# A change to a kernel

A Trainium2 kernel in raw Bass. Each change is traced through the code before it is run; then its result is given, and at the end why.

## The inputs

From the reference program:

~~~python
kernel_name = 'mk_prb_d1_jaxref_r8_1b20d5'
~~~

The reference program's inputs, by name, type and shape:

~~~text
L0_attn_hidden_states: float32 [1, 1024, 512]
L0_attn_q_weight: float32 [512, 512]
L0_attn_q_scale: float32 [512]
L0_attn_k_weight: float32 [128, 512]
L0_attn_k_scale: float32 [128]
L0_attn_v_weight: float32 [128, 512]
L0_attn_v_scale: float32 [128]
L0_attn_o_weight: float32 [512, 512]
L0_attn_o_scale: float32 [512]
L0_ffn_gate_t: int32 [1792, 512]
L0_ffn_up_t: int32 [1792, 512]
L0_ffn_down_t: int32 [512, 1792]
L0_ffn_gate_s: float32 [1792]
L0_ffn_up_s: float32 [1792]
L0_ffn_down_s: float32 [512]
~~~

## The kernel

This version passes the check below. Parts that the changes do not touch are left out, as marked.

~~~python
from contextlib import ExitStack
import concourse.bass as bass
from concourse import mybir
F32 = mybir.dt.float32
F16 = mybir.dt.float16
I32 = mybir.dt.int32
U8 = mybir.dt.uint8
ALU = mybir.AluOpType
ACT = mybir.ActivationFunctionType
AX = mybir.AxisListType
P = 128
D = 16
EPS = 1e-5
SMALL = 1e-8
HUGE = 1e6
VTOP = 16384.0
TINY = 1e-30
TOP = 3e38
EXPONENT = 0x7F800000
POW_MIN, POW_MAX = 2.0 ** -126, 2.0 ** 126
Q_GAIN = 16.0
LIFT = 16384.0
def layer_kernel(nc, x, wq, wk, wv, wo, wq_rows, wk_rows, wv_rows, wo_rows, sq, sk, sv, so, gate, up, down, sg, su, sd, out,
                 q_scratch, k_scratch, o_scratch, r_scratch):
    T, H = x.shape
    HC = H // P
    TT = T // P
    HALF = T // 2
    NH, NKV = wq.shape[1] // D, wk.shape[1] // D
    KV = NKV * D
    REP = NH // NKV
    FT = gate.shape[0]
    QT = NH * D // P
    HPT = P // D
    TERMS = 3
    KROWS = TERMS * D
    SROWS = KROWS + 2
    HI = P // 2
    UNITS = REP * HALF // P
    NQKV = (NH + 2 * NKV) * D
    SCALE = float(D) ** -0.5
    NG = NKV
    NP = NG // 2
    STEPS = 2 * TT
    FU = 2 * FT
    assert KV == P and HC * P == H and QT * P == NH * D and TT % 4 == 0
    K_, V_ = "k", "v"
    PROJ = [K_, 0, V_] + list(range(1, QT))
# ... lines 49 to 58 left out
    def steps_of(order):
        return [(step[0], int(step[1:])) for step in order.split()]
    pe_order, dve_order, act_order = steps_of(pe_order), steps_of(dve_order), steps_of(act_order)
    T_AT = [n for kind, n in pe_order[:pe_order.index(("T", 0))] if kind == "F"][-1]
    NORM_GROUPS = [(0, 4), (4, 8)]
    SIGNS = [n for kind, n in act_order if kind == "N"]
    SUM_AT = [n for kind, n in pe_order[pe_order.index(("S", 1)):] if kind == "A"][0]
    assert T_AT % 2 == 0 and len(PROJ) == 6
    assert pe_order.index(("T", 0)) > pe_order.index(("A", UNITS - 1))
    assert [n for kind, n in pe_order if kind in "FU"] == list(range(FU))
    assert dve_order.index(("A", SUM_AT - 1)) < dve_order.index(("S", 1)) < dve_order.index(("A", SUM_AT))
    assert [n for kind, n in dve_order if kind == "F"] == list(range(FU))
    for order in (pe_order, dve_order):
        assert [n for kind, n in order if kind == "A"] == list(range(2 * UNITS))
    assert [n for kind, n in act_order if kind == "F"] == list(range(FU))
    VY = PROJ.index(V_) % 2
    WF_BUFS = 4
    NORM = [(t, 0, T) for t in range(QT - 1)] + [(QT - 1, 0, HALF), (QT - 1, HALF, HALF)]
    NU = len(NORM)
    O_INVERT, O_NORM, O_SPLIT = [15, 19, 23, 27], [18, 22, 26, 29], [19, 23, 27, 30]
    FILL = 4
    FILLS = [(i, f, part) for i in range(FILL) for f in range(FT) for part in range(2)]
    D_OUT = [20, 24, 28]
    tail = "O0 C0 O1 O2 C1 C2 O3 D4 D5 O4 O5 D6 O6 O7 D7"
    assert tail.split()[-2:] == [f"O{TT - 1}", f"D{TT - 1}"]
    tail = [(step[0], int(step[1:])) for step in tail.split()]
    T_STEP = 1
    BLOCK = TT * REP
    ROUND = [0, 2, 1, 3]
    def key_tile(r, j):
        return (j + (TT // 2) * (r >= REP // 2)) % TT
    def entry(j, i):
        e = j * REP + i
        e += j > T_STEP
        return e
    def score_bank(e):
        return 4 + e % 3
    T_ENTRY = (T_STEP + 1) * REP
    assert (BLOCK + 1) % 3 == 0
    LATE_SCORES = [4, 5, 6, 3]
    LATE_T = 2
    FILL_BANKS = [0, 1]
    O_BANK = [2, 3, 0, 1]
    LATE = (NG - 1) * STEPS
    def bank_of(gp, s, i):
        if gp * 2 * STEPS + s >= LATE:
            return LATE_SCORES[i]
        return score_bank(entry(s % TT, i))
    def exps_before(e):
        return e - 2 if e - 3 < T_ENTRY else max(e - 3, T_ENTRY)
    def at(gp, s):
        gp = gp + s // (2 * STEPS)
        s = s % (2 * STEPS)
        return gp, s // STEPS, s % STEPS // TT, s % TT
    with ExitStack() as ctx:
        def sb(name, shape, dt):
            return ctx.enter_context(nc.sbuf_tensor(name, shape, dt))
        def sem(name):
            return ctx.enter_context(nc.semaphore(name))
        ps = ctx.enter_context(nc.psum_tensor("ps", [P, 8, 512], F32))
        def bank_pair(r):
            return ps[:, 2 * r:2 * r + 2, :].rearrange("p b n -> p (b n)")
        ident = sb("ident", [P, P], F32)
# ... lines 122 to 171 left out
        qst = sb("qst", [P, 2, 2, REP, HALF], F16)
        natural = qst[:, :, :, :, :].rearrange("p a b h n -> p (a b h n)").bitcast(F32)[:, 0:(QT + 2) * H]
        natural = natural.rearrange("p (t c) -> p t c", c=H)
        kA = sb("kA", [P, 2, HALF], F16)
        kB = sb("kB", [P, 2, HALF], F16)
# ... lines 177 to 190 left out
        nmx = sb("nmx", [P, 2, UNITS], F32)
# ... lines 192 to 259 left out
        q_loaded = [[sem(f"q_loaded{a}{b}") for b in range(2)] for a in range(2)]
        kA_loaded = [sem(f"kA_loaded{a}") for a in range(2)]
        kB_loaded = [sem(f"kB_loaded{a}") for a in range(2)]
        shift_loaded = [[sem(f"shift_loaded{a}{b}") for b in range(2)] for a in range(2)]
        rows_ready = sem("rows_ready")
        rows_free = sem("rows_free")
        maxT_ready = sem("maxT_ready")
        max_taken = sem("max_taken")
        shift_step = sem("shift_step")
        shift_ready = sem("shift_ready")
        scores_ready = sem("scores_ready")
        scores_free = sem("scores_free")
# ... lines 272 to 287 left out
        ff_ready = sem("ff_ready")
# ... lines 289 to 292 left out
        def normalize_io(eng, u):
            t, c0, n = NORM[u]
            for hf in range((c0 + n) // HALF):
                eng.wait_ge(osb_free[hf], 16 * (2 * t + 3))
            heads = o_scratch.rearrange("(h z d) n -> h z d n", z=2, d=D)[t * HPT:(t + 1) * HPT]
            eng.dma_start(rsum[:, u, 0:n // D],
                          heads[:, 1, 0, c0:c0 + n].rearrange("h (b n) -> h b n", b=D)).then_inc(sums_loaded[u], 16)
            if t >= 2:
                eng.wait_ge(o_split, t - 1)
            eng.dma_start(y[:, t % 2, c0:c0 + n], heads[:, 0, :, c0:c0 + n]).then_inc(num_loaded[u], 16)
            eng.wait_ge(rsum_ready, u + 1)
            rec = r_scratch[t * HPT:(t + 1) * HPT, c0:c0 + n]
            eng.dma_start(rec.rearrange("h (b n) -> h b n", b=D), rsum[:, u, 0:n // D]).then_inc(rsum_stored[u], 16)
            eng.wait_ge(rsum_stored[u], 16)
            if t >= 1:
                eng.wait_ge(normed, t)
            eng.dma_start(ga[:, c0:c0 + n], rec.unsqueeze(1).to_broadcast([HPT, D, n])).then_inc(rec_loaded[u], 16)
        def rescale(n):
            return k_down[:, 0:1] if PROJ[n] == K_ else q_up[:, PROJ[n]:PROJ[n] + 1]
# ... lines 312 to 314 left out
        def _(sp):
            def load_queries(g, par, hf):
                src = q_scratch[bass.ds(g * REP, REP), :, :, hf * HALF:(hf + 1) * HALF]
                for low in (0, HI):
                    sp.dma_start(qst[low:low + KROWS, par, hf],
                                 src.rearrange("h t d n -> (t d) h n")).then_inc(q_loaded[par][hf], 16)
            def load_keys(buf, loaded, g, par):
                src = k_scratch[bass.ds(g, 1)].rearrange("g t d n -> (g t d) n")
                for b in range(2):
                    sp.dma_start(buf[b * HI:b * HI + KROWS, par, :],
                                 src[:, b * HALF:(b + 1) * HALF]).then_inc(loaded[par], 16)
            def load_shift(v, par, hf):
                sp.wait_ge(shift_ready, v + 1)
                for low in (0, HI):
                    for part in range(2):
                        row = low + KROWS + part
                        dst = qst[row:row + 1, par, hf].rearrange("p h n -> p (h n)")
                        sp.dma_start(dst, shp[:, hf, part, :]).then_inc(shift_loaded[par][hf], 16)
            def load_weights(w_, c0, loaded):
                sp.dma_start(wt[:, :, c0:c0 + w_.shape[1]], w_.rearrange("(c p) o -> p c o", p=P)).then_inc(loaded, 16)
# ... lines 335 to 380 left out
            def half_ended(gp, s, last):
# ... lines 382 to 384 left out
                if not last:
                    sp.wait_ge(scores_ready, (v + 1) * REP * TT)
                    load_queries(g + 2, par, hf)
                    if hf == 0:
                        sp.wait_ge(rows_ready, (g + 1) * 2 * UNITS)
                        load_keys(kA, kA_loaded, g + 2, par)
                    else:
                        load_keys(kB, kB_loaded, g + 2, par)
                if not last or par == 0:
                    load_shift(v + 2, 1 - par, hf)
                sp.wait_ge(pv_free, v + 3)
                sp.dma_start(o_scratch[bass.ds(g * (REP * 2 * D), REP * 2 * D), hf * HALF:(hf + 1) * HALF],
                             osb[:, hf, :]).then_inc(osb_free[hf], 16)
            load_shift(1, 0, 1)
            for gp in range(NP - 1):
                for s in range(TT, 2 * STEPS + 1, TT):
                    half_ended(gp, s, False)
            for s in range(TT, 2 * STEPS + 1, TT):
                half_ended(NP - 1, s, True)
                if s >= STEPS + TT:
# ... lines 405 to 411 left out
        def _(pool):
            def add_residual(i):
                to = ffn[i]
                if i == TT - 1:
                    to = att[:, i % 2, :]
                    pool.wait_ge(att_ready, 2 * i + 2)
                else:
                    pool.wait_ge(ff_ready, i + 1)
                pool.wait_ge(res_loaded[i % 3], 16 * (i // 3 + 1))
                nc.gpsimd.tensor_tensor(to, to, res[:, i % 3, :], ALU.add).then_inc(res_added, 1)
            def load_ffn(f):
                pool.dma_start(wf[:, f % WF_BUFS, 0, :], gate[f]).then_inc(wf_loaded[f % WF_BUFS], 16)
                pool.dma_start(wf[:, f % WF_BUFS, 1, :], up[f]).then_inc(wf_loaded[f % WF_BUFS], 16)
            nc.gpsimd.memset(ident[:, :], 0.0).then_inc(pool_step, 1)
            pool.wait_ge(pool_step, 1)
            nc.gpsimd.affine_select(out=ident[:, :], in_=ident[:, :], compare_op=ALU.not_equal, fill=1.0, base=0,
                                    pattern=[[-1, P]], channel_multiplier=1).then_inc(consts_ready, 1)
# ... lines 429 to 446 left out
            def hidden_low(w):
                f, hf = w // 2, w % 2
                pool.wait_ge(hhi_ready, w + 1)
                nc.gpsimd.tensor_tensor(hlo[:, f, hf * HALF:(hf + 1) * HALF], hb[:, w % 2, :],
                                        hhi[:, f, hf * HALF:(hf + 1) * HALF], ALU.subtract).then_inc(hlo_ready, 1)
            def split_max(v, hf):
                pool.wait_ge(max_taken, v + 1)
                nc.gpsimd.tensor_tensor(shp[:, hf, 0, :], mxs[:, :], ones[0:UNITS, :], ALU.mult).then_inc(shift_step, 1)
                pool.wait_ge(shift_step, v + 1)
                nc.gpsimd.tensor_tensor(shp[:, hf, 1, :], mxs[:, :], shp[:, hf, 0, :], ALU.subtract).then_inc(shift_ready, 1)
            for w in range(FU):
# ... lines 458 to 460 left out
                if hf == 0 and 1 <= f <= FT - WF_BUFS:
                    pool.wait_ge(up_ready, w)
                    load_ffn(f + WF_BUFS - 1)
                if w == FU - 1:
                    pool.wait_ge(vext_ready, 1)
                    nc.gpsimd.tensor_copy(vcur[:, 0, :, :], vext[:, :, 0, :]).then_inc(vcur_ready, 1)
                hidden_low(w)
            pool.dma_start(wd[:, :, :], down.rearrange("(f p) h -> p f h", p=P)).then_inc(wd_loaded, 16)
            def next_values(g, par):
                pool.wait_ge(probs_free, 2 + STEPS * g)
                nc.gpsimd.tensor_copy(vcur[:, 1 - par, :, :],
                                      vext[:, :, bass.ds(g + 1, 1), :].rearrange("p k g d -> p k (g d)")).then_inc(vcur_ready, 1)
            for gp in range(NP - 1):
                for par in range(2):
                    split_max(gp * 4 + par * 2 + 1, 1)
                    next_values(gp * 2 + par, par)
                    split_max(gp * 4 + par * 2 + 2, 0)
            split_max(2 * NG - 3, 1)
            next_values(NG - 2, 0)
            split_max(2 * NG - 2, 0)
            normalize_io(pool, 0)
            split_max(2 * NG - 1, 1)
            for u in range(1, QT - 1):
                normalize_io(pool, u)
            for i in range(TT):
                if i >= 3:
                    pool.wait_ge(res_added, i - 2)
                pool.dma_start(res[:, i % 3, :], x_v[i]).then_inc(res_loaded[i % 3], 16)
                if i >= 2:
                    add_residual(i - 2)
# ... lines 491 to 493 left out
        def _(act):
# ... lines 495 to 500 left out
            def xhi_copy(i):
                act.wait_ge(xT_ready, i + 1)
                nc.scalar.copy(xhi[:, :, i * P:(i + 1) * P],
                               ps[:, i % 4, :].rearrange("p (c n) -> p c n", c=HC)).then_inc(xhi_ready, 1)
            weights = [(wk_loaded, NH * D, KV), (wq_loaded, 0, NH * D), (wv_loaded, NH * D + KV, KV)]
            def hidden_high(n):
                f, hf = n // 2, n % 2
                act.wait_ge(h_ready, n + 1)
                nc.scalar.copy(hhi[:, f, hf * HALF:(hf + 1) * HALF], hb[:, n % 2, :]).then_inc(hhi_ready, 1)
            def take_max(v, bank):
                act.wait_ge(maxT_ready, v + 1)
                act.wait_ge(shift_ready, v)
                nc.scalar.activation(mxs[:, :], ps[0:UNITS, bank, 0:P], ACT.Copy, scale=1.0 / LIFT).then_inc(max_taken, 1)
            splits = 0
            for kind, n in act_order:
# ... lines 516 to 557 left out
                elif kind == "X":
                    splits += 1
                    act.wait_ge(guarded, 2 * n + 2)
                    act.wait_ge(out_factors_ready, 1 if PROJ[n] == K_ else 2)
                    if splits > 2:
                        act.wait_ge(parts_stored[(splits - 1) % 2], 16 * TERMS * ((splits - 1) // 2))
# ... lines 564 to 579 left out
            gam_reg = [[act.alloc_register(f"gam_reg{par}{r}") for r in range(REP)] for par in range(2)]
            def load_scale(g, par, r):
                act.reg_load(gam_reg[par][r], gam_words[0:1, bass.ds(g * REP + r, 1)])
            def exps(gp, s, last):
                gp_, par, hf, j = at(gp, s)
                step = gp * (2 * STEPS) + s
                if j == T_STEP + 1 and not (last and s >= STEPS + TT):
                    take_max(gp * 4 + s // TT + 1, LATE_T if step >= LATE else score_bank(T_ENTRY))
                act.wait_ge(probs_free, step + 1)
                for i, r in enumerate(ROUND):
                    act.wait_ge(scores_ready, step * REP + i + 1)
                    nc.scalar.activation(probs[:, s % 2, r, :], ps[:, bank_of(gp, s, i), :], ACT.Exp,
                                         scale=gam_reg[par][r]).then_inc(scores_free, 1)
                if hf == 1 and j >= TT - REP and not (last and par == 1):
                    load_scale(gp_ * 2 + par + 1, 1 - par, j - (TT - REP))
            def take_output(gp, s):
                _, par, hf, _ = at(gp, s - 1)
                v = gp * 4 + s // TT - 1
                act.wait_ge(probs_free, (v + 1) * TT + 2)
                act.wait_ge(osb_free[hf], 16 * (gp * 2 + par + 1))
                nc.scalar.copy(osb[:, hf, :], ps[:, 7, :]).then_inc(pv_free, 1)
            def o_high(u):
                t, c0, n = NORM[u]
                act.wait_ge(normed, u + 1)
                nc.scalar.copy(oparts[:, t, 0, c0:c0 + n], y[:, t % 2, c0:c0 + n]).then_inc(o_hi, 1)
# ... lines 605 to 626 left out
        def _(dve):
# ... lines 628 to 631 left out
            def ln_result(ins):
                nonlocal ln
                ln += 1
                ins.then_inc(ln_step, 1)
                dve.wait_ge(ln_step, ln)
            def x_stats(i):
                dve.wait_ge(x_loaded[i], 16)
                ln_result(nc.vector.bn_stats(stats[:, i % 2, :], xin[:, i, :]))
                nc.vector.bn_aggr(mv[:, i, :], stats[:, i % 2, :]).then_inc(stats_ready, 1)
            def half_variance(b):
                of = slice(*NORM_GROUPS[b])
                dve.wait_ge(stats_ready, NORM_GROUPS[b][1])
                ln_result(nc.vector.tensor_scalar(half_var[:, of], mv[:, of, 1], EPS, -0.5, ALU.add, ALU.mult))
            def inverse_std(b):
                of = slice(*NORM_GROUPS[b])
                dve.wait_ge(std_ready, b + 1)
                ln_result(nc.vector.reciprocal(rstd[:, of], std[:, of]))
                ln_result(nc.vector.tensor_tensor(newton[:, of], rstd[:, of], rstd[:, of], ALU.mult))
                ln_result(nc.vector.tensor_tensor(newton[:, of], newton[:, of], half_var[:, of], ALU.mult))
                ln_result(nc.vector.scalar_tensor_tensor(out=rstd[:, of], in0=newton[:, of], scalar=1.5, in1=rstd[:, of],
                                                         op0=ALU.add, op1=ALU.mult))
            def normalize(i):
                if i >= 4:
                    dve.wait_ge(xT_ready, i - 3)
                nc.vector.tensor_scalar(xn[:, i % 4, :], xin[:, i, :], mv[:, i, 0:1], rstd[:, i:i + 1],
                                        ALU.subtract, ALU.mult).then_inc(xn_ready, 1)
            def x_low(i):
                dve.wait_ge(xhi_ready, i + 1)
                nc.vector.tensor_tensor(xlo[:, :, i * P:(i + 1) * P],
                                        ps[:, i % 4, :].rearrange("p (c n) -> p c n", c=HC),
                                        xhi[:, :, i * P:(i + 1) * P], ALU.subtract).then_inc(xlo_ready, 1)
            steps = 0
            def step(ins):
                nonlocal steps
                steps += 1
                ins.then_inc(factor_step, 1)
                dve.wait_ge(factor_step, steps)
# ... lines 669 to 684 left out
            def guard(v_, n_):
                nonlocal guards
                mask, repl, less = gb[:, 0:n_], ga[:, 0:n_], gr[:, 0:n_]
                nc.vector.tensor_scalar(less, v_, HUGE, -HUGE, ALU.min, ALU.max).then_inc(guard_step, 1)
                nc.vector.tensor_scalar(mask, v_, 0.0, 0.0, ALU.mult, ALU.not_equal).then_inc(guard_step, 1)
                dve.wait_ge(guard_step, guards + 1)
                nc.vector.scalar_tensor_tensor(out=repl, in0=v_, scalar=0.0, in1=less, op0=ALU.max,
                                               op1=ALU.min).then_inc(guard_step, 1)
                guards += 3
                dve.wait_ge(guard_step, guards)
                return nc.vector.copy_predicated(v_, mask, repl)
            def row_max(n, hf, idx):
                dve.wait_ge(rows_ready, n + 1)
                nc.vector.tensor_reduce(nmx[:, hf, idx:idx + 1], bank_pair(idx % 2), AX.X, ALU.max,
                                        negate=True).then_inc(rows_free, 1)
            splits = 0
            for kind, n in dve_order:
# ... lines 702 to 778 left out
                elif kind == "G":
                    dve.wait_ge(guarded, 2 * n + 1)
                    guard(y[:, n % 2, HALF:T], HALF).then_inc(guarded, 1)
                elif kind == "X":
                    splits += 1
# ... lines 784 to 803 left out
                    step(nc.vector.tensor_scalar(vg[:, 2:3], vg[:, 1:2], TINY, 1.0 / VTOP, ALU.max, ALU.mult))
                    nc.vector.reciprocal(vg[:, 3:4], vg[:, 2:3]).then_inc(vscale_ready, 1)
                elif kind == "A":
                    row_max(n, n // UNITS, n % UNITS)
            def step_rows(gp, s, last):
                gp_, par, hf, j = at(gp, s)
                with_rows = not (last and (par == 1 or s == 2 * STEPS))
                ga_ = gp_ * 2 + par + 1
                if with_rows:
                    row_max(ga_ * (2 * UNITS) + hf * UNITS + 2 * j, hf, 2 * j)
                    row_max(ga_ * (2 * UNITS) + hf * UNITS + 2 * j + 1, hf, 2 * j + 1)
            def invert(u):
                dve.wait_ge(sums_loaded[u], 16)
                n = NORM[u][2] // D
                nc.vector.reciprocal(rsum[:, u, 0:n], rsum[:, u, 0:n]).then_inc(rsum_ready, 1)
            def normalize_output(u):
                t, c0, n = NORM[u]
                dve.wait_ge(num_loaded[u], 16)
                dve.wait_ge(rec_loaded[u], 16)
                nc.vector.tensor_tensor(y[:, t % 2, c0:c0 + n], y[:, t % 2, c0:c0 + n], ga[:, c0:c0 + n],
                                        ALU.mult).then_inc(normed, 1)
            def o_low(u):
                t, c0, n = NORM[u]
                dve.wait_ge(o_hi, u + 1)
                nc.vector.tensor_tensor(oparts[:, t, 1, c0:c0 + n], y[:, t % 2, c0:c0 + n], oparts[:, t, 0, c0:c0 + n],
                                        ALU.subtract).then_inc(o_split, 1)
            def down_out(i):
                if i < FILL:
                    dve.wait_ge(down_strips_ready, 4 * (i + 1))
                else:
                    dve.wait_ge(down_ready, i - FILL + 1)
                bank = FILL_BANKS[i % 2] if i < FILL else i
                nc.vector.tensor_tensor(ffn[i], ps[:, bank, :], dsb[:, :], ALU.mult).then_inc(ff_ready, 1)
            def rows_out(i):
                dve.wait_ge(oproj_ready, i + 1)
                if i >= 2:
                    dve.wait_ge(out_ready, i - 1)
                nc.vector.tensor_tensor(att[:, i % 2, :], ps[:, O_BANK[i % FILL], :], sob[:, :], ALU.mult).then_inc(att_ready, 1)
                dve.wait_ge(att_ready, 2 * i + 1)
                guard(att[:, i % 2, :], H).then_inc(att_ready, 1)
                if i < TT - 1:
                    dve.wait_ge(att_ready, 2 * i + 2)
                    sum_out(i)
            def sum_out(i):
                dve.wait_ge(res_added, i + 1)
                dve.wait_ge(ff_ready, i + 1)
                nc.vector.tensor_tensor(ffn[i], ffn[i], att[:, i % 2, :], ALU.add).then_inc(out_ready, 1)
            step_rows(0, 0, False)
            for gp in range(NP - 1):
                for s in range(1, 2 * STEPS + 1):
                    step_rows(gp, s, False)
            for s in range(1, 2 * STEPS):
                step_rows(NP - 1, s, True)
                if s in O_INVERT:
                    invert(O_INVERT.index(s))
                if s in O_NORM:
                    normalize_output(O_NORM.index(s))
                if s in O_SPLIT:
                    o_low(O_SPLIT.index(s))
                if s in D_OUT:
                    down_out(D_OUT.index(s))
            down_out(FILL - 1)
            for kind, i in tail:
                if kind == "C":
                    (invert, normalize_output, o_low)[i](NU - 1)
                elif kind == "D":
                    down_out(i)
# ... lines 871 to 875 left out
        def _(pe):
            pe.wait_ge(consts_ready, 1)
            def transpose_x(i):
                pe.wait_ge(xn_ready, i + 1)
                if i >= 4:
                    pe.wait_ge(xlo_ready, i - 3)
                for c in range(HC):
                    mm = nc.tensor.transpose(ps[:, i % 4, c * P:(c + 1) * P], xn[:, i % 4, c * P:(c + 1) * P], ident[:, :])
                mm.then_inc(xT_ready, 1)
            def spread_gain(stage):
                if stage == 0:
                    pe.wait_ge(gain_ready, 1)
                    nc.tensor.transpose(ps[0:1, 6, 0:P], gain[:, 0:1], ident[:, :]).then_inc(gainT_ready, 1)
                else:
                    pe.wait_ge(gmax_ready, 1)
                    pe.wait_ge(consts_ready, 2)
                    nc.tensor.matmul(ps[:, 6, P:P + 1], ones[0:1, :], gain[0:1, 1:2], start=True,
                                     stop=True).then_inc(gspread_ready, 1)
            def sum_magnitudes(part):
                if part == 0:
                    pe.wait_ge(consts_ready, 2)
                    pe.wait_ge(diag_v_ready, 1)
                    mm = nc.tensor.matmul(ps[:, 7, KV:2 * KV], ones[:, :], vdiag[:, :], start=True, stop=True)
                else:
                    pe.wait_ge(diag_o_ready, HC)
                    pe.wait_ge(rows_free, SUM_AT + 1)
                    mm = nc.tensor.matmul(ps[:, 2 * (SUM_AT % 2), :], ones[:, :], ga[:, 0:H], start=True, stop=True)
                mm.then_inc(sums_ready, 1)
# ... lines 904 to 961 left out
            def half_rows(par, hf, idx, b):
                head, qt = idx // (HALF // P), idx % (HALF // P)
                low = b * HI
                return nc.tensor.matmul(ps[:, 2 * (idx % 2) + b, :],
                                        qst[low:low + KROWS, par, hf, head, qt * P:(qt + 1) * P],
                                        kA[low:low + KROWS, par, :], start=True, stop=True)
            def rows(n, par, hf, idx):
                pe.wait_ge(rows_free, n + 1)
                half_rows(par, hf, idx, 0)
                half_rows(par, hf, idx, 1).then_inc(rows_ready, 1)
            def transpose_max(v, hf, bank):
                pe.wait_ge(rows_free, 2 + (v + 1) * UNITS)
                nc.tensor.transpose(ps[0:UNITS, bank, 0:P], nmx[:, hf, :], ident[:, :]).then_inc(maxT_ready, 1)
            for kind, n in pe_order:
# ... lines 976 to 990 left out
                elif kind == "A":
                    if n == 0:
                        pe.wait_ge(y_ready, len(PROJ))
                        pe.wait_ge(kA_loaded[0], 32)
                    if n % UNITS == 0:
                        pe.wait_ge(q_loaded[0][n // UNITS], 32)
                    if n == SUM_AT:
                        pe.wait_ge(factors_ready, 3)
                    rows(n, 0, n // UNITS, n % UNITS)
                elif kind == "T":
                    pe.wait_ge(h_ready, T_AT)
                    transpose_max(0, 0, 6)
            def down_strips(i, f, part):
                if f == 0 and part == 0:
                    if i == 0:
                        pe.wait_ge(wd_loaded, 16)
                        pe.wait_ge(rows_free, 2 + NG * 2 * UNITS)
                    elif i >= 2:
                        pe.wait_ge(ff_ready, i - 1)
                for c in range(P // 32):
                    lo = i * P + c * 32
                    mm = nc.tensor.matmul(ps[32 * c:32 * c + 32, FILL_BANKS[i % 2], :], (hhi, hlo)[part][:, f, lo:lo + 32],
                                          wd[:, f, :], start=(f == 0 and part == 0),
                                          stop=(f == FT - 1 and part == 1))
                    if f == FT - 1 and part == 1:
                        mm.then_inc(down_strips_ready, 1)
            def down_proj(i, f, part):
                if f == 0 and part == 0:
                    if i < 7:
                        pe.wait_ge(scores_free, 3 + NG * STEPS * REP)
                    else:
                        pe.wait_ge(pv_free, 2 + 2 * NG)
                mm = nc.tensor.matmul(ps[:, i, :], (hhi, hlo)[part][:, f, i * P:(i + 1) * P], wd[:, f, :],
                                      start=(f == 0 and part == 0), stop=(f == FT - 1 and part == 1))
                if f == FT - 1 and part == 1:
                    mm.then_inc(down_ready, 1)
            def scores(gp, s, last, opening=False):
                gp_, par, hf, j = at(gp, s)
                step = gp * (2 * STEPS) + s
                block_ = gp * 4 + s // TT
                if j == 0:
                    pe.wait_ge(q_loaded[par][hf], 32 * (gp_ + 1))
                    pe.wait_ge(shift_loaded[par][hf], 64 * (gp_ + 1))
                    if hf == 0:
                        pe.wait_ge(kB_loaded[par], 32 * (gp_ + 1))
                with_rows = not (last and par == 1)
                if with_rows and j == 0:
                    pe.wait_ge(q_loaded[1 - par][hf], 32 * (gp_ + par + 1))
                    if hf == 0:
                        pe.wait_ge(kA_loaded[1 - par], 32 * (gp_ + par + 1))
                if not with_rows:
                    fill = list(range(len(FILLS) * (s - STEPS) // STEPS, len(FILLS) * (s - STEPS + 1) // STEPS))
                transposes = not (last and s >= STEPS + TT)
                for i, r in enumerate(ROUND):
                    kt = key_tile(r, j)
                    half = kt // (TT // 2)
                    low = half * HI
                    e = entry(j, i)
                    if step >= LATE:
                        if LATE_SCORES[i] == 3:
                            pe.wait_ge(rows_free, 2 + NG * 2 * UNITS)
                        pe.wait_ge(scores_free, 3 + (step - 1) * REP + min(i + 1 + (step == LATE), REP))
                    else:
                        pe.wait_ge(scores_free, block_ * BLOCK + exps_before(e) + 3)
                        if e - 3 == T_ENTRY and transposes:
                            pe.wait_ge(max_taken, block_ + 2)
                    if opening and i == 2:
                        pe.wait_ge(h_ready, FU)
                    nc.tensor.matmul(ps[:, bank_of(gp, s, i), :],
                                     kB[low:low + SROWS, par, kt % (TT // 2) * P:(kt % (TT // 2) + 1) * P],
                                     qst[low:low + SROWS, par, hf, r, :], start=True, stop=True).then_inc(scores_ready, 1)
                    idx = 2 * j + i // 2
                    if with_rows and i < REP - 1:
                        if i % 2 == 0:
                            pe.wait_ge(rows_free, (gp_ * 2 + par + 1) * (2 * UNITS) + hf * UNITS + idx + 1)
                        mm = half_rows(1 - par, hf, idx, 1 - half)
                        if i % 2 == 1:
                            mm.then_inc(rows_ready, 1)
                        if i == REP - 2:
                            half_rows(1 - par, hf, idx, half).then_inc(rows_ready, 1)
                    if i % 2 == 1 and with_rows and not opening:
                        times_values(gp, s - 1, i // 2, 2)
                    elif i == REP - 1 and not with_rows:
                        times_values(gp, s - 1, 0, 1)
                        for n in fill:
                            down_strips(*FILLS[n])
                if j == T_STEP and transposes and step < LATE:
                    pe.wait_ge(scores_free, block_ * BLOCK + exps_before(T_ENTRY) + 3)
                    transpose_max(block_ + 1, 1 - hf, score_bank(T_ENTRY))
                elif j == T_STEP and transposes:
                    transpose_max(block_ + 1, 1 - hf, LATE_T)
            def times_values(gp, s, part, cut):
                gp_, par, hf, j = at(gp, s)
                step_ = gp * (2 * STEPS) + s
                if part == 0:
                    if j == 0:
                        pe.wait_ge(pv_free, gp * 4 + s // TT + 2)
                        if hf == 0:
                            pe.wait_ge(vcur_ready, gp * 2 + par + 1)
                    pe.wait_ge(scores_free, 3 + (step_ + 1) * REP)
                of = slice(part * (HALF // cut), (part + 1) * (HALF // cut))
                for r in range(REP):
                    mm = nc.tensor.matmul(ps[32 * r:32 * r + 32, 7, of], vcur[:, par, key_tile(r, j), :],
                                          probs[:, s % 2, r, of], start=(j == 0 and part == 0),
                                          stop=(j == TT - 1 and part == cut - 1))
                if part == cut - 1:
                    mm.then_inc(probs_free, 1)
            pe.wait_ge(h_ready, FU - 1)
            pe.wait_ge(kones_ready, 2)
            scores(0, 0, False, opening=True)
            for gp in range(NP - 1):
                for s in range(2 * STEPS):
                    scores(gp, s + 1, False)
            for s in range(2 * STEPS - 1):
                scores(NP - 1, s + 1, True)
            times_values(NP - 1, 2 * STEPS - 1, 0, 1)
            def out_proj(i):
                pe.wait_ge(sign_wo_ready, 1)
                pe.wait_ge(o_split, NU if i >= TT // 2 else NU - 1)
                if i < FILL:
                    if O_BANK[i] == LATE_T:
                        pe.wait_ge(max_taken, 2 * NG)
                    elif O_BANK[i] in FILL_BANKS:
                        pe.wait_ge(ff_ready, FILL - 1 + O_BANK[i])
                    else:
                        pe.wait_ge(scores_free, 3 + NG * STEPS * REP)
                else:
                    pe.wait_ge(att_ready, 2 * (i - FILL) + 1)
                for t in range(QT):
                    for part in range(2):
                        mm = nc.tensor.matmul(ps[:, O_BANK[i % FILL], :], oparts[:, t, part, i * P:(i + 1) * P], sgno[:, t, :],
                                              start=(t == 0 and part == 0), stop=(t == QT - 1 and part == 1))
                mm.then_inc(oproj_ready, 1)
            for kind, i in tail:
                if kind == "O":
# ... lines 1126 to 1130 left out
_INS = ["x", "wq", "wk", "wv", "wo", "wq_rows", "wk_rows", "wv_rows", "wo_rows", "sq", "sk", "sv", "so", "gate", "up", "down", "sg", "su", "sd"]
def kernel(L0_attn_hidden_states, L0_attn_q_weight, L0_attn_q_scale, L0_attn_k_weight, L0_attn_k_scale,
# ... lines 1133 to 1137 left out
    _, T, H = L0_attn_hidden_states.shape
    FT = L0_ffn_gate_t.shape[0] // P
    def columns(v):
        return np.ascontiguousarray(np.asarray(v).reshape(-1, P).T)
    def tiles(w):
        w = np.asarray(w).reshape(FT, P, H // P, P)
        return np.ascontiguousarray(w.transpose(0, 3, 2, 1)).reshape(FT, P, H)
    def turned(w):
        return np.ascontiguousarray(np.asarray(w).T)
    def rows(w):
        return np.ascontiguousarray(np.asarray(w))
    def row(v):
        return np.ascontiguousarray(np.asarray(v).reshape(1, -1))
# ... lines 1151 to 1161 left out
    NH = arrays["wq"].shape[1] // D
    NKV = arrays["wk"].shape[1] // D
    nc = bacc.Bacc("TRN2", target_bir_lowering=False, num_devices=1)
    args = [nc.dram_tensor(n, arrays[n].shape, mybir.dt.from_np(arrays[n].dtype), kind="ExternalInput").ap() for n in _INS]
    args.append(nc.dram_tensor("out", (T, H), F32, kind="ExternalOutput").ap())
    args.append(nc.dram_tensor("q_scratch", (NH, 3, D, T), F16, kind="Internal").ap())
    args.append(nc.dram_tensor("k_scratch", (NKV, 3, D, T), F16, kind="Internal").ap())
    args.append(nc.dram_tensor("o_scratch", (NH * 2 * D, T), F32, kind="Internal").ap())
    args.append(nc.dram_tensor("r_scratch", (NH, T), F32, kind="Internal").ap())
# ... lines 1171 to 1174 left out
~~~

## The check

Each version is built for the chip and then run in the instruction-level simulator with its race detector on. The run must end, and the outputs must be finite and agree with the reference within bounds. A version can fail by a data race, a semaphore race, a deadlock, NaN or inf, wrong values, a read of memory that it has not written, or a refusal by the build. The simulator fills memory that was never written with NaN and refuses most reads of bytes that still belong to an earlier tile.

## Change 1, to the kernel above

~~~diff
--- before.py
+++ after.py
@@ -78,7 +78,7 @@
     O_INVERT, O_NORM, O_SPLIT = [15, 19, 23, 27], [18, 22, 26, 29], [19, 23, 27, 30]
     FILL = 4
     FILLS = [(i, f, part) for i in range(FILL) for f in range(FT) for part in range(2)]
-    D_OUT = [20, 24, 28]
+    D_OUT = [21, 25, 29]
     tail = "O0 C0 O1 O2 C1 C2 O3 D4 D5 O4 O5 D6 O6 O7 D7"
     assert tail.split()[-2:] == [f"O{TT - 1}", f"D{TT - 1}"]
     tail = [(step[0], int(step[1:])) for step in tail.split()]
@@ -96,10 +96,20 @@
     T_ENTRY = (T_STEP + 1) * REP
     assert (BLOCK + 1) % 3 == 0
     LATE_SCORES = [4, 5, 6, 3]
-    LATE_T = 2
-    FILL_BANKS = [0, 1]
-    O_BANK = [2, 3, 0, 1]
-    LATE = (NG - 1) * STEPS
+    LATE_T = 0
+    LATE_T_STEP = 4
+    FILL_BANKS = [2, 1]
+    O_BANK = [0, 3, 2, 1]
+    LATE = (NG - 1) * STEPS - 5
+    ROWS_END = LATE + (2 * NG * UNITS - 2 * UNITS - 2 * LATE)
+    QUOTAS = [3] * 8 + [2] * 2 + [7] * 8 + [10, 9, 9]
+    assert LATE % TT > T_STEP and ROWS_END - 1 == (2 * NG - 2) * TT + LATE_T_STEP
+    assert LATE + len(QUOTAS) == NG * STEPS and sum(QUOTAS) == len(FILLS) and sum(QUOTAS[:ROWS_END - LATE]) == 2 * FT
+    def t_step(block_):
+        return LATE_T_STEP if block_ == 2 * NG - 2 else T_STEP
+    def fills_of(step):
+        done = sum(QUOTAS[:step - LATE])
+        return FILLS[done:done + QUOTAS[step - LATE]]
     def bank_of(gp, s, i):
         if gp * 2 * STEPS + s >= LATE:
             return LATE_SCORES[i]
@@ -390,11 +400,13 @@
                         load_keys(kA, kA_loaded, g + 2, par)
                     else:
                         load_keys(kB, kB_loaded, g + 2, par)
-                if not last or par == 0:
+                if not last or (par == 0 and hf == 0):
                     load_shift(v + 2, 1 - par, hf)
                 sp.wait_ge(pv_free, v + 3)
                 sp.dma_start(o_scratch[bass.ds(g * (REP * 2 * D), REP * 2 * D), hf * HALF:(hf + 1) * HALF],
                              osb[:, hf, :]).then_inc(osb_free[hf], 16)
+                if last and par == 0 and hf == 1:
+                    load_shift(v + 2, 1 - par, hf)
             load_shift(1, 0, 1)
             for gp in range(NP - 1):
                 for s in range(TT, 2 * STEPS + 1, TT):
@@ -478,9 +490,10 @@
             split_max(2 * NG - 3, 1)
             next_values(NG - 2, 0)
             split_max(2 * NG - 2, 0)
-            normalize_io(pool, 0)
+            for u in range(2):
+                normalize_io(pool, u)
             split_max(2 * NG - 1, 1)
-            for u in range(1, QT - 1):
+            for u in range(2, QT - 1):
                 normalize_io(pool, u)
             for i in range(TT):
                 if i >= 3:
@@ -583,7 +596,7 @@
             def exps(gp, s, last):
                 gp_, par, hf, j = at(gp, s)
                 step = gp * (2 * STEPS) + s
-                if j == T_STEP + 1 and not (last and s >= STEPS + TT):
+                if j == t_step(step // TT) + 1 and not (last and s >= STEPS + TT):
                     take_max(gp * 4 + s // TT + 1, LATE_T if step >= LATE else score_bank(T_ENTRY))
                 act.wait_ge(probs_free, step + 1)
                 for i, r in enumerate(ROUND):
@@ -807,11 +820,16 @@
                     row_max(n, n // UNITS, n % UNITS)
             def step_rows(gp, s, last):
                 gp_, par, hf, j = at(gp, s)
-                with_rows = not (last and (par == 1 or s == 2 * STEPS))
+                step = gp * (2 * STEPS) + s
                 ga_ = gp_ * 2 + par + 1
-                if with_rows:
+                if step < LATE:
                     row_max(ga_ * (2 * UNITS) + hf * UNITS + 2 * j, hf, 2 * j)
                     row_max(ga_ * (2 * UNITS) + hf * UNITS + 2 * j + 1, hf, 2 * j + 1)
+                elif step < ROWS_END:
+                    unit = 2 * UNITS + LATE + step
+                    dve.wait_ge(rows_ready, unit + 1)
+                    nc.vector.tensor_reduce(nmx[:, 1, unit % UNITS:unit % UNITS + 1], bank_pair(0), AX.X, ALU.max,
+                                            negate=True).then_inc(rows_free, 1)
             def invert(u):
                 dve.wait_ge(sums_loaded[u], 16)
                 n = NORM[u][2] // D
@@ -853,6 +871,8 @@
                 for s in range(1, 2 * STEPS + 1):
                     step_rows(gp, s, False)
             for s in range(1, 2 * STEPS):
+                if s in D_OUT:
+                    down_out(D_OUT.index(s))
                 step_rows(NP - 1, s, True)
                 if s in O_INVERT:
                     invert(O_INVERT.index(s))
@@ -860,8 +880,6 @@
                     normalize_output(O_NORM.index(s))
                 if s in O_SPLIT:
                     o_low(O_SPLIT.index(s))
-                if s in D_OUT:
-                    down_out(D_OUT.index(s))
             down_out(FILL - 1)
             for kind, i in tail:
                 if kind == "C":
@@ -1004,8 +1022,10 @@
                 if f == 0 and part == 0:
                     if i == 0:
                         pe.wait_ge(wd_loaded, 16)
+                        pe.wait_ge(rows_free, 2 + 2 * UNITS + 2 * LATE)
+                    elif i == 1:
                         pe.wait_ge(rows_free, 2 + NG * 2 * UNITS)
-                    elif i >= 2:
+                    else:
                         pe.wait_ge(ff_ready, i - 1)
                 for c in range(P // 32):
                     lo = i * P + c * 32
@@ -1024,43 +1044,33 @@
                                       start=(f == 0 and part == 0), stop=(f == FT - 1 and part == 1))
                 if f == FT - 1 and part == 1:
                     mm.then_inc(down_ready, 1)
-            def scores(gp, s, last, opening=False):
+            def scores(gp, s, opening=False):
                 gp_, par, hf, j = at(gp, s)
-                step = gp * (2 * STEPS) + s
                 block_ = gp * 4 + s // TT
                 if j == 0:
                     pe.wait_ge(q_loaded[par][hf], 32 * (gp_ + 1))
                     pe.wait_ge(shift_loaded[par][hf], 64 * (gp_ + 1))
                     if hf == 0:
                         pe.wait_ge(kB_loaded[par], 32 * (gp_ + 1))
-                with_rows = not (last and par == 1)
-                if with_rows and j == 0:
-                    pe.wait_ge(q_loaded[1 - par][hf], 32 * (gp_ + par + 1))
-                    if hf == 0:
-                        pe.wait_ge(kA_loaded[1 - par], 32 * (gp_ + par + 1))
-                if not with_rows:
-                    fill = list(range(len(FILLS) * (s - STEPS) // STEPS, len(FILLS) * (s - STEPS + 1) // STEPS))
-                transposes = not (last and s >= STEPS + TT)
+                    if block_ < 2 * NG - 2:
+                        pe.wait_ge(q_loaded[1 - par][hf], 32 * (gp_ + par + 1))
+                        if hf == 0:
+                            pe.wait_ge(kA_loaded[1 - par], 32 * (gp_ + par + 1))
                 for i, r in enumerate(ROUND):
                     kt = key_tile(r, j)
                     half = kt // (TT // 2)
                     low = half * HI
                     e = entry(j, i)
-                    if step >= LATE:
-                        if LATE_SCORES[i] == 3:
-                            pe.wait_ge(rows_free, 2 + NG * 2 * UNITS)
-                        pe.wait_ge(scores_free, 3 + (step - 1) * REP + min(i + 1 + (step == LATE), REP))
-                    else:
-                        pe.wait_ge(scores_free, block_ * BLOCK + exps_before(e) + 3)
-                        if e - 3 == T_ENTRY and transposes:
-                            pe.wait_ge(max_taken, block_ + 2)
+                    pe.wait_ge(scores_free, block_ * BLOCK + exps_before(e) + 3)
+                    if e - 3 == T_ENTRY:
+                        pe.wait_ge(max_taken, block_ + 2)
                     if opening and i == 2:
                         pe.wait_ge(h_ready, FU)
-                    nc.tensor.matmul(ps[:, bank_of(gp, s, i), :],
+                    nc.tensor.matmul(ps[:, score_bank(e), :],
                                      kB[low:low + SROWS, par, kt % (TT // 2) * P:(kt % (TT // 2) + 1) * P],
                                      qst[low:low + SROWS, par, hf, r, :], start=True, stop=True).then_inc(scores_ready, 1)
                     idx = 2 * j + i // 2
-                    if with_rows and i < REP - 1:
+                    if i < REP - 1:
                         if i % 2 == 0:
                             pe.wait_ge(rows_free, (gp_ * 2 + par + 1) * (2 * UNITS) + hf * UNITS + idx + 1)
                         mm = half_rows(1 - par, hf, idx, 1 - half)
@@ -1068,17 +1078,45 @@
                             mm.then_inc(rows_ready, 1)
                         if i == REP - 2:
                             half_rows(1 - par, hf, idx, half).then_inc(rows_ready, 1)
-                    if i % 2 == 1 and with_rows and not opening:
+                    if i % 2 == 1 and not opening:
                         times_values(gp, s - 1, i // 2, 2)
-                    elif i == REP - 1 and not with_rows:
-                        times_values(gp, s - 1, 0, 1)
-                        for n in fill:
-                            down_strips(*FILLS[n])
-                if j == T_STEP and transposes and step < LATE:
+                if j == T_STEP:
                     pe.wait_ge(scores_free, block_ * BLOCK + exps_before(T_ENTRY) + 3)
                     transpose_max(block_ + 1, 1 - hf, score_bank(T_ENTRY))
-                elif j == T_STEP and transposes:
-                    transpose_max(block_ + 1, 1 - hf, LATE_T)
+            def late_scores(gp, s):
+                gp_, par, hf, j = at(gp, s)
+                step = gp * (2 * STEPS) + s
+                if j == 0:
+                    pe.wait_ge(q_loaded[par][hf], 32 * (gp_ + 1))
+                    pe.wait_ge(shift_loaded[par][hf], 64 * (gp_ + 1))
+                    if hf == 0:
+                        pe.wait_ge(kB_loaded[par], 32 * (gp_ + 1))
+                for i, r in enumerate(ROUND):
+                    kt = key_tile(r, j)
+                    low = kt // (TT // 2) * HI
+                    if step > LATE:
+                        pe.wait_ge(scores_free, 3 + (step - 1) * REP + i + 1)
+                    elif LATE_SCORES[i] == 3:
+                        pe.wait_ge(rows_free, 2 + 2 * UNITS + 2 * LATE)
+                    else:
+                        pe.wait_ge(scores_free, 3 + last_use[LATE_SCORES[i]])
+                    nc.tensor.matmul(ps[:, LATE_SCORES[i], :],
+                                     kB[low:low + SROWS, par, kt % (TT // 2) * P:(kt % (TT // 2) + 1) * P],
+                                     qst[low:low + SROWS, par, hf, r, :], start=True, stop=True).then_inc(scores_ready, 1)
+                if step < ROWS_END:
+                    unit = 2 * UNITS + LATE + step
+                    pe.wait_ge(rows_free, 2 + unit)
+                    for b in range(2):
+                        mm = nc.tensor.matmul(ps[:, b, :],
+                                              qst[b * HI:b * HI + KROWS, 1, 1, unit % UNITS // (HALF // P),
+                                                  unit % (HALF // P) * P:(unit % (HALF // P) + 1) * P],
+                                              kA[b * HI:b * HI + KROWS, 1, :], start=True, stop=True)
+                    mm.then_inc(rows_ready, 1)
+                times_values(gp, s - 1, 0, 1)
+                for fill in fills_of(step):
+                    down_strips(*fill)
+                if step == ROWS_END - 1:
+                    transpose_max(2 * NG - 1, 1, LATE_T)
             def times_values(gp, s, part, cut):
                 gp_, par, hf, j = at(gp, s)
                 step_ = gp * (2 * STEPS) + s
@@ -1097,12 +1135,15 @@
                     mm.then_inc(probs_free, 1)
             pe.wait_ge(h_ready, FU - 1)
             pe.wait_ge(kones_ready, 2)
-            scores(0, 0, False, opening=True)
-            for gp in range(NP - 1):
-                for s in range(2 * STEPS):
-                    scores(gp, s + 1, False)
-            for s in range(2 * STEPS - 1):
-                scores(NP - 1, s + 1, True)
+            last_use = {}
+            for step in range(LATE):
+                for i in range(REP):
+                    last_use[bank_of(step // (2 * STEPS), step % (2 * STEPS), i)] = step * REP + i + 1
+            scores(0, 0, opening=True)
+            for step in range(1, LATE):
+                scores((step - 1) // (2 * STEPS), (step - 1) % (2 * STEPS) + 1)
+            for step in range(LATE, NG * STEPS):
+                late_scores((step - 1) // (2 * STEPS), (step - 1) % (2 * STEPS) + 1)
             times_values(NP - 1, 2 * STEPS - 1, 0, 1)
             def out_proj(i):
                 pe.wait_ge(sign_wo_ready, 1)
~~~

### Trace

1. The hunks, in diff order.
   - Constants: `D_OUT` is one later. `LATE_T` goes 2→0, `FILL_BANKS` [0,1]→[2,1], `O_BANK` [2,3,0,1]→[0,3,2,1], and `LATE` is five steps earlier. `ROWS_END`, `QUOTAS`, `t_step` and `fills_of` are new.
   - SP: the last `load_shift` moves after the `o_scratch` store.
   - Pool: `normalize_io(pool, 1)` moves before `split_max(2 * NG - 1, 1)`.
   - ACT: `take_max` is placed by `t_step`.
   - DVE: `step_rows` does one unit per late step in banks 0 and 1, and `down_out` moves to the head of the step.
   - PE: `down_strips` gets new waits, `scores` loses its late part, `late_scores` is new, and so is `last_use`.

2. Sizes. The assertions and shapes give NG=8, REP=4, TT=8, STEPS=16, UNITS=16 and HALF=512. `LATE`=112-5=107, and `ROWS_END`=107+(256-32-214)=117. `QUOTAS` has 21 entries, which sum to 24+4+56+28=112=8·FT with FT=14; the first ten sum to 28=2·FT. 107%8=3 exceeds 1, and 116=112+4. The new assertions hold for FT=14, which the flat 7 per step of the former schedule also suits.

3. Does every row unit still get one matmul pair and one reduction? Steps 0..106 do two each after the first 32 units, so units 32..245. Late unit = 32+107+step gives 246 at step 107, 250 at 111 and 255 at 116. Both PE and DVE use this formula. 246%16=6 and half 1 match group 7, and `qst[..., 1, 1]` and `kA[..., 1, :]` were waited for at steps 104 and 96. Complete.

4. Is the single late pair safe? `pe.wait_ge(rows_free, 2 + unit)` with base 2 means units up to unit-1 are reduced. For unit 246, unit 244 (pair 0) is covered, and each later unit waits for its predecessor. Banks 2 and 3 were last read by unit 245. Both bank 3 of step 107 and `down_strips` 0 in bank 2 wait for 2+32+214=248, which is 246 units. Fill tile 1 in bank 1 waits for 258, that is, all units. Ordered.

5. Score banks at step 107. Step 106 has j=2 and entries 9..12, so banks 4,5,6,4. `last_use` is 428 for bank 4, 426 for bank 5 and 427 for bank 6, and the waits add the base 3. From step 108 the wait for exp i of the previous step matches `LATE_SCORES[i]`. `last_use` is assigned before `late_scores` is called. Bank 6's maximum is guarded by `e - 3 == T_ENTRY` at step 106.

6. Does switching `times_values` from two cuts to one inside block 13 break accumulation? The start at step 104 clears the bits of bank 7. The first half sets columns 0..255 and the second half overwrites the rest. From step 106's values on, all 512 columns are set and add. The Trainium skill's PSUM page says a matmul without the first flag adds where the bit is set, so the sums hold.

7. The last maximum. `transpose_max(15, 1, 0)` follows step 116 on PE and waits for 2+256 row frees. ACT's `take_max(15)` falls at j=5 of block 14, step 117, reading `LATE_T`=0. The previous one is at step 106 with `score_bank(8)`=6. Consistent.

8. Could the moved Pool and SP work block this? `normalize_io(1)` needs `rsum_ready` 2 (DVE step s=19) and `normed` 1 (s=18). Neither needs shift 15, which is wanted at PE step 120. SP stores half 13 first, then waits for `shift_ready` 16. The store needs `pv_free` 16 only, met by the output copy of block 13. ACT's placement of `o_high` is left out; any place close to the `O_NORM` steps leaves no cycle.

9. Fill output. Tile 0 ends at step 116 and `down_out(0)` is at s=21 (117). Tile 1 fills steps 117..120 and is taken at 121. Tile 2 fills 121..124 in bank 2 after `ff_ready` 1, and is taken at 125. Tile 3 fills 125..127 after `ff_ready` 2. `ff_ready` is then 4 after `down_out(FILL - 1)`.

10. The output projection, whose code is unchanged but whose constants moved. For i=0, bank 0 equals `LATE_T`, so the wait is `max_taken` 16: met. For i=1, bank 3 is outside `FILL_BANKS`, so the wait is for all scores: met.
   For i=2, bank 2 lies in `FILL_BANKS`, and the line is `pe.wait_ge(ff_ready, FILL - 1 + O_BANK[i])`, that is 3+2=5. For i=3, bank 1 gives 4. Formerly i=2 had bank 0 and waited for 3, the count when fill tile 2 had left bank 0. The expression takes the bank number as the tile's position in `FILL_BANKS`, which no longer holds for bank 2.

11. Can `ff_ready` reach 5 before `out_proj(2)`? The printed increments are those of `down_out`, one per call; the waits `ff_ready, i + 1` in `add_residual` and `i - 1` in `down_strips` agree with a base of 0. After four fill tiles the value is 4. The fifth comes from `down_out(4)`, the D4 entry of `tail`: "O0 C0 O1 O2 C1 C2 O3 D4 ...". In DVE's loop D4 follows O2, and `rows_out(2)` waits for `oproj_ready` 3, which only `out_proj(2)` supplies. In addition `down_out(4)` waits for `down_ready` 1 from `down_proj(4)`, which stands after O2 if PE walks the tail in order. The last branches of both tail loops are left out, but both loops iterate over `tail`, and the printed branches run in place.

12. Follow the stop. PE sits in `out_proj(2)` with `ff_ready` at 4. DVE takes rows 0 and 1, then waits for `oproj_ready` 3. Pool waits for later results. Nothing else increments `ff_ready` in the printed code, so the wait is never met.

13. Weighing. The row units, bank hand-overs, quotas and the shift path close. The wait for 5 on `ff_ready` in `out_proj(2)` cannot be met on any schedule. The forecast is a hang in the tail; the residual doubt is the unprinted tail branches.

Verdict before the run: it deadlocks (chance of passing: 4 in 100).

### Result

The version deadlocked.

~~~text
DeadlockException: Deadlock detected!
simulate(): machine quiescent with 22 timeline(s) still parked — deadlock:
  Core 0: DVE waits for PE, PE waits for DVE.
  Core 0: DVE is stuck at I-3073 (EventSemaphore, just before kernel.py:859): oproj_ready (Sem227) is 2 and must be >= 3. PE I-7425 (Matmult, kernel.py:1162) would add 1, but comes 7 instructions after I-7418, where PE is stuck; 5 more instructions would add to it.
  Cor
~~~

## Trying a fix

Step 10 names the fault. DVE's wait for `oproj_ready` 3 (it is 2) is `rows_out(2)`; the increment it lacks lies behind PE's stop at I-7418, in `out_proj(2)`. The wait must use the position in `FILL_BANKS`. The message is cut after these two engines.

~~~diff
--- before.py
+++ after.py
@@ -1153,5 +1153,5 @@
                         pe.wait_ge(max_taken, 2 * NG)
                     elif O_BANK[i] in FILL_BANKS:
-                        pe.wait_ge(ff_ready, FILL - 1 + O_BANK[i])
+                        pe.wait_ge(ff_ready, FILL - 1 + FILL_BANKS.index(O_BANK[i]))
                     else:
                         pe.wait_ge(scores_free, 3 + NG * STEPS * REP)
~~~

Bank 2 has position 0, so `out_proj(2)` waits for `ff_ready` 3, after fill tile 2 was read; bank 1 has position 1, so `out_proj(3)` waits for 4, after tile 3. Both counts come before D4, so the cycle opens and both banks stay guarded. No other printed line uses a bank as a position. The remaining risk is a race or wrong value in the tail that the stop hid, or in left-out lines. Chance of passing: 90 in 100.

The patched version passed the check.

The passing run confirms that `FILL_BANKS.index(O_BANK[i])` gives reachable counts and that no further fault hid behind the stop in the simulator; the patched version was not run on a chip. It cures the fault: each wait still covers the last read of its fill bank, by tile 2 or tile 3. No order beyond that is added, and no part of the change is given up.

## Why change 1 failed

The rule comes from the code: before `out_proj(i)` overwrites a fill bank, the wait must count the `down_out` calls up to that bank's last fill tile, and no more than PE's own later work allows. Before the change, banks 0 and 1 stood at positions 0 and 1 of `FILL_BANKS`, so the bank number happened to give the right count. A chip would hang too, since the Trainium skill's page on hangs names an unsatisfiable semaphore wait as a cause; not run.

The trace in hindsight. Steps 10 to 12 decided it and hold. Step 11 rested partly on the left-out tail branches; the message and the repair support that reading. Step 8 left ACT's `o_high` placement open; the patched version keeps the same Pool and SP moves and passes, which settles in the simulator that they do not block.

To carry over. When a bank table is changed, check each semaphore wait whose count is computed from a bank number. Its target must cover the last use of the bank that it guards, and every increment that it needs must be able to come without work that the waiting engine does only after the wait.
